# A change to a kernel

A Trainium2 kernel in Tile for eight cores. Each change is traced through the code before it is run; then its result is given, and at the end why.

## The inputs

From the reference program:

~~~python
kernel_name = 'mk_adj_preln_d1_adj_r2_ddd8a1'
~~~

The reference program's inputs, by name, type and shape, before any split over the cores:

~~~text
x: bfloat16 [64, 128, 128]
adj: bfloat16 [64, 128, 128]
L0_gnn_w_se: bfloat16 [3, 128]
L0_gnn_b_se: bfloat16 [3]
L0_gnn_conv1_w: bfloat16 [128, 128, 1]
L0_gnn_bn1_g: bfloat16 [128]
L0_gnn_bn1_b: bfloat16 [128]
L0_gnn_bn1_m: bfloat16 [128]
L0_gnn_bn1_v: bfloat16 [128]
L0_gnn_conv2_w: bfloat16 [128, 128, 17]
L0_gnn_bn2_g: bfloat16 [128]
L0_gnn_bn2_b: bfloat16 [128]
L0_gnn_bn2_m: bfloat16 [128]
L0_gnn_bn2_v: bfloat16 [128]
L0_gnn_w_msg: bfloat16 [128, 128]
L0_gnn_b_msg: bfloat16 [128]
L0_gnn_w_ih: bfloat16 [384, 256]
L0_gnn_b_ih: bfloat16 [384]
L0_gnn_w_hh: bfloat16 [384, 128]
L0_gnn_b_hh: bfloat16 [384]
~~~

## The kernel

This version passes the check below.

~~~python
from contextlib import ExitStack
import concourse.bass as bass
import concourse.tile as tile
from concourse import mybir
from concourse.libnrt import PhysicalAddress
from concourse.replica_groups import get_dma_mask_from_physical, logical_to_physical_core_id
from concourse.masks import make_identity
BF = mybir.dt.bfloat16
F32 = mybir.dt.float32
AF = mybir.ActivationFunctionType
OP = mybir.AluOpType
ET = mybir.EngineType
EPS = 1e-5
NCORE = 8
G = 8
CH = 4
def input_shard_spec():
    s = ("core_a", "core_b", "hbm")
    return {"x": (s, None, None), "adj": (s, None, None)}
def kernel(tc, ins, outs):
    nc = tc.nc
    out = outs[0]
    p = "L0_gnn_"
    V, S, P, T = nc.vector, nc.scalar, nc.gpsimd, nc.tensor
    with tc.tile_pool(name="const", bufs=1) as cp, \
         tc.tile_pool(name="work", bufs=1) as wp, \
         tc.tile_pool(name="rot", bufs=5) as rp, \
         tc.tile_pool(name="ps", bufs=8, space=bass.MemoryType.PSUM) as pp, \
         ExitStack() as es:
        def ps(name, tag="ps", bufs=6):
            return pp.tile([128, 512], F32, tag=tag, bufs=bufs, name=name)
        def psb(name, tag="ps", bufs=6):
            return pp.tile([128, 1024], BF, tag=tag, bufs=bufs, name=name)
        wz = cp.tile([128, 512], BF, name="wz")
        epst = cp.tile([128, 1], F32, name="epst")
        junk = cp.tile([128, 2], F32, name="junk")
        V.memset(epst[:], EPS)
        V.memset(wz[:], 0.0)
        x_sb = wp.tile([128, CH, 2, 128], BF, name="x_sb")
        m_sb = wp.tile([128, CH, 2, 128], BF, name="m_sb")
        w2_sb = cp.tile([128, 128, 17], BF, name="w2_sb")
        w1_sb = cp.tile([128, 128], BF, name="w1_sb")
        wm_sb = cp.tile([128, 128], BF, name="wm_sb")
        wih_sb = cp.tile([128, 3, 256], BF, name="wih_sb")
        whh_sb = cp.tile([128, 3, 128], BF, name="whh_sb")
        wse_sb = cp.tile([3, 128], BF, name="wse_sb")
        bn = {(l, q): cp.tile([128, 1], BF, name=f"bn{l}{q}") for l in (1, 2) for q in "vgmb"}
        bih = cp.tile([128, 3], BF, name="bih")
        bhh = cp.tile([128, 3], BF, name="bhh")
        bmsg = cp.tile([128, 128], BF, name="bmsg")
        bse = cp.tile([128, 3], BF, name="bse")
        V.memset(bmsg[:], 0.0)
        iz = cp.tile([128, 128], BF, name="iz")
        ident = cp.tile([128, 128], BF, name="ident")
        V.memset(iz[:], 0.0)
        xv = ins["x"][:, :, :].rearrange("b n d -> (b n) d").rearrange("(c p j) d -> p c (j d)", c=CH, j=2)
        mv = ins["adj"][:, :, :].rearrange("b n d -> (b n) d").rearrange("(c p j) d -> p c (j d)", c=CH, j=2)
        col = lambda n: ins[p + n][:].rearrange("(k p) -> p k", p=128)
        def bnload(eng, l, q):
            eng.dma_start(out=bn[l, q][:], in_=col(f"bn{l}_{q}"))
        xf = x_sb[:].rearrange("p c j d -> p c (j d)")
        es.enter_context(tc.manual_schedule(engines={ET.PE, ET.Activation, ET.DVE, ET.Pool}))
        nc.sync.dma_start(out=xf[:, 0:2], in_=xv[:, 0:2])
        bnload(nc.scalar, 1, "v")
        bnload(nc.gpsimd, 1, "g")
        nc.sync.dma_start(out=w2_sb[:].rearrange("o c k -> o (c k)"), in_=ins[p + "conv2_w"][:, :, :].rearrange("o c k -> o (c k)"))
        S.activation(out=junk[:, 0:1], in_=epst[:], func=AF.Sqrt)
        nc.scalar.dma_start(out=w1_sb[:], in_=ins[p + "conv1_w"][:, :, :].rearrange("o c k -> o (c k)"))
        bnload(nc.gpsimd, 1, "m")
        nc.sync.dma_start(out=xf[:, 2:4], in_=xv[:, 2:4])
        bnload(nc.gpsimd, 1, "b")
        bnload(nc.scalar, 2, "v")
        bnload(nc.gpsimd, 2, "m")
        bnload(nc.scalar, 2, "g")
        bnload(nc.gpsimd, 2, "b")
        P.affine_select(out=ident[:], in_=iz[:], compare_op=OP.not_equal, fill=1.0, base=0, pattern=[[-1, 128]], channel_multiplier=1)
        nc.gpsimd.dma_start(out=bse[:], in_=ins[p + "b_se"][:].rearrange("(a d) -> a d", a=1).to_broadcast([128, 3]))
        nc.gpsimd.dma_start(out=bmsg[0:1, :], in_=ins[p + "b_msg"][:].rearrange("(a d) -> a d", a=1))
        nc.sync.dma_start(out=m_sb[:].rearrange("p c j d -> p c (j d)"), in_=mv)
        nc.sync.dma_start(out=wse_sb[:], in_=ins[p + "w_se"][:, :])
        nc.sync.dma_start(out=wm_sb[:], in_=ins[p + "w_msg"][:, :])
        nc.sync.dma_start(out=wih_sb[:], in_=ins[p + "w_ih"][:, :].rearrange("(k o) c -> o k c", o=128))
        nc.sync.dma_start(out=whh_sb[:], in_=ins[p + "w_hh"][:, :].rearrange("(k o) c -> o k c", o=128))
        nc.sync.dma_start(out=bih[:], in_=col("b_ih"))
        nc.sync.dma_start(out=bhh[:], in_=col("b_hh"))
        half = cp.tile([128, 128], BF, name="half")
        nhalf = cp.tile([128, 128], BF, name="nhalf")
        ones = cp.tile([128, 128], BF, name="ones")
        blk8 = cp.tile([128, G, 128], BF, name="blk8")
        lrT = wp.tile([128, 2, 128], BF, name="lrT")
        lnm = cp.tile([128, G, 16], BF, name="lnm")
        rnm = cp.tile([128, G, 16], BF, name="rnm")
        blk = cp.tile([128, G], BF, name="blk")
        bone = cp.tile([128, G], BF, name="bone")
        st = wp.tile([128, CH * 2, 6], F32, name="st")
        mv2 = wp.tile([128, CH * 2, 2], F32, name="mv2")
        sd = wp.tile([128, CH * 2], F32, name="sd")
        rstd = wp.tile([128, CH * 2], F32, name="rstd")
        nmr = wp.tile([128, CH * 2], F32, name="nmr")
        bsd = cp.tile([128, 2], F32, name="bsd")
        brs = cp.tile([128, 2], F32, name="brs")
        bsc = cp.tile([128, 2], F32, name="bsc")
        bsm = cp.tile([128, 2], F32, name="bsm")
        bbi = cp.tile([128, 2], F32, name="bbi")
        hrz = cp.tile([128, 2], F32, name="hrz")
        hrt = cp.tile([128, 2], F32, name="hrt")
        nb = cp.tile([128, 2], F32, name="nb")
        xn = wp.tile([128, CH, 2, 128], BF, name="xn")
        hT = wp.tile([128, 1024], BF, name="hT")
        h1 = wp.tile([128, 1024], BF, name="h1")
        xcT = wp.tile([128, 1024], BF, name="xcT")
        nmpT = wp.tile([128, 1024], BF, name="nmpT")
        wt = cp.tile([128, 11, 128], BF, name="wt")
        wseT = cp.tile([128, 3], BF, name="wseT")
        wE = cp.tile([128, 9, 128], BF, name="wE")
        wO = cp.tile([128, 10, 128], BF, name="wO")
        wD = cp.tile([128, 2, 9, 128], BF, name="wD")
        h1s = wp.tile([128, G, 64], BF, name="h1s")
        qb = wp.tile([128, 1024], BF, name="qb")
        hq = wp.tile([128, 1024], BF, name="hq")
        mT = wp.tile([128, G, 128], BF, name="mT")
        E = wp.tile([128, G, 128], BF, name="E")
        A = wp.tile([128, G, 128], BF, name="A")
        msg = wp.tile([128, G, 128], BF, name="msg")
        rT = wp.tile([128, G, 128], BF, name="rT")
        sq = wp.tile([128, G, 3], F32, name="sq")
        sqs = wp.tile([128, G], F32, name="sqs")
        V.memset(rnm[:], 0.0)
        V.memset(lnm[:], 0.0)
        V.memset(lnm[:, :, 3:5], -1.0)
        V.memset(rnm[:, :, 5:7], -1.0)
        V.memset(bone[:], 1.0)
        V.memset(ones[:], 0.0)
        V.memset(ones[0:1, :], 1.0)
        P.affine_select(out=bone[:], in_=bone[:], compare_op=OP.is_ge, fill=0.0, base=0, pattern=[[-16, G]], channel_multiplier=1)
        P.affine_select(out=blk[:], in_=bone[:], compare_op=OP.is_ge, fill=0.0, base=15, pattern=[[16, G]], channel_multiplier=-1)
        P.memset(wO[:, 0, :], 0.0)
        P.memset(wO[:, 9, :], 0.0)
        P.tensor_copy(out=blk8[:], in_=blk[:].unsqueeze(2).to_broadcast([128, G, 128]))
        def bst(i):
            V.bn_stats(out=st[:, i, :], in_=x_sb[:, i // 2, i % 2, :])
        def bag(i):
            V.bn_aggr(out=mv2[:, i, :], in_=st[:, i, :])
        def rs(a, b, part):
            sl = slice(a, b)
            if part == 0:
                S.activation(out=sd[:, sl], in_=mv2[:, sl, 1], func=AF.Sqrt, bias=epst[:], scale=1.0)
            elif part == 1:
                V.reciprocal(out=rstd[:, sl], in_=sd[:, sl])
            else:
                V.scalar_tensor_tensor(out=nmr[:, sl], in0=mv2[:, sl, 0], scalar=-1.0, in1=rstd[:, sl], op0=OP.mult, op1=OP.mult)
        def norm(i, eng):
            c, j = i // 2, i % 2
            if eng is V:
                V.tensor_scalar(out=xn[:, c, j, :], in0=x_sb[:, c, j, :], scalar1=mv2[:, i, 0:1],
                                scalar2=rstd[:, i:i + 1], op0=OP.subtract, op1=OP.mult)
            else:
                S.activation(out=xn[:, c, j, :], in_=x_sb[:, c, j, :], func=AF.Relu,
                             scale=rstd[:, i:i + 1], bias=nmr[:, i:i + 1])
        def xT(c):
            pt = psb(f"pxT{c}")
            ptv = pt[:, 0:256].rearrange("d (j q) -> d j q", j=2)
            for j in range(2):
                T.transpose(ptv[:, j, :], xn[:, c, j, :], ident[:])
            return ptv
        def xTev(c, ptv, eng):
            o = hT[:, c * 256:(c + 1) * 256].rearrange("d (q j) -> d q j", j=2)
            i = ptv.rearrange("d j q -> d q j")
            if eng is V:
                V.tensor_scalar(out=o, in0=i, scalar1=0.0, scalar2=None, op0=OP.max)
            else:
                S.activation(out=o, in_=i, func=AF.Relu)
        def conv1(c):
            pc = ps(f"pc1_{c}")
            T.matmul(pc[:, 0:256], wt[:, 0, :], hT[:, c * 256:(c + 1) * 256], start=True, stop=True)
            return pc
        def conv1ev(c, pc):
            S.activation(out=h1[:, c * 256:(c + 1) * 256].rearrange("c (g j n) -> c g j n", g=2, j=2),
                         in_=pc[:, 0:256].rearrange("c (g n j) -> c g j n", g=2, j=2), func=AF.Relu, scale=bsc[:, 0:1], bias=bbi[:, 0:1])
        def conv1b():
            pc = ps("pc1_23", tag="cv", bufs=2)
            T.matmul(pc[:], wt[:, 0, :], hT[:, 512:1024], start=True, stop=True)
            return pc
        def conv1bev(pc):
            S.activation(out=h1[:, 512:1024].rearrange("c (g j n) -> c g j n", g=4, j=2),
                         in_=pc[:].rearrange("c (g n j) -> c g j n", g=4, j=2), func=AF.Relu, scale=bsc[:, 0:1], bias=bbi[:, 0:1])
        def w2tr(pw, taps):
            for i, k in enumerate(taps):
                T.transpose(pw[:, i * 128:(i + 1) * 128], w2_sb[:, :, k], ident[:])
        pwz = ps("pwz", tag="cv", bufs=2)
        def warm(n, w=512):
            for t in range(n):
                T.matmul(pwz[:, 0:w], wz[:, 0:128], wz[:, 0:w], start=True, stop=True)
        def wev(dst, pw, n, eng):
            (V.tensor_copy if eng is V else S.copy)(out=dst, in_=pw[:, 0:n])
        h1v = h1[:].rearrange("c (g j n) -> c j g n", g=G, j=2)
        pc2 = {}
        PIECES = [(0, 0, 256), (1, 256, 256), (2, 512, 256), (3, 768, 128), (3, 896, 128)]
        def win(d):
            return max(0, -d), min(64, 64 - d)
        def yv(i):
            W = PIECES[i][2]
            return pc2[i][:, 0:W].rearrange("o (g n j) -> o j g n", j=2, n=64)
        def conv2d(a, b):
            if a == 0:
                pc2[0] = ps("pc2_0", tag="cv", bufs=2)
            y = yv(0)
            steps = [(k, None) for k in (4, 0, 1, 2, 3, 5, 6, 7)] + [(k, j) for k in range(8) for j in range(2)] + [(8, None)]
            for n in range(a, b):
                k, j = steps[n]
                if j is None:
                    lo, hi = win(k - 4)
                    T.matmul(y[:, :, :, lo:hi], wE[:, k, :], h1v[:, :, 0:2, lo + k - 4:hi + k - 4], start=(n == 0), stop=(n == len(steps) - 1))
                else:
                    d = k - 4 + j
                    lo, hi = win(d)
                    T.matmul(y[:, j, :, lo:hi], wO[:, k + 1, :], h1v[:, 1 - j, 0:2, lo + d:hi + d], start=False, stop=False)
        ORD = (4, 0, 1, 2, 3, 5, 6, 7, 8)
        p1 = {}
        def convsum(c):
            (P if c == 3 else V).tensor_tensor(out=h1s[:, 2 * c:2 * c + 2, :], in0=h1v[:, 0, 2 * c:2 * c + 2, :], in1=h1v[:, 1, 2 * c:2 * c + 2, :], op=OP.add)
        def convP(c):
            p1[c] = ps(f"p1_{c}") if c < 3 else ps(f"p1_{c}", tag="cv", bufs=2)
            pv = p1[c][:, 0:128].rearrange("o (g n) -> o g n", g=2)
            for k in ORD:
                lo, hi = win(k - 4)
                T.matmul(pv[:, :, lo:hi], wE[:, k, :], h1s[:, 2 * c:2 * c + 2, lo + k - 4:hi + k - 4], start=(k == 4), stop=(k == 8))
        def convq(c):
            sl = slice(c * 256, c * 256 + 256)
            S.activation(out=qb[:, sl].rearrange("o (n j) -> o n j", j=2), in_=p1[c][:, 0:128].unsqueeze(2).to_broadcast([128, 128, 2]),
                         func=AF.Identity, scale=bsc[:, 1:2], bias=bbi[:, 1:2])
        def convh(c):
            sl = slice(c * 256, c * 256 + 256)
            (P if c > 1 else V).tensor_tensor(out=hq[:, sl], in0=hT[:, sl], in1=qb[:, sl], op=OP.add)
        def convY(i, j):
            _, t0, W = PIECES[i]
            if j == 0:
                pc2[i] = ps(f"pc2_{i}", tag="cv", bufs=2)
            g0, gn = t0 // 128, W // 128
            for k in ORD:
                lo, hi = win(k - 4)
                T.matmul(yv(i)[:, j, :, lo:hi], wD[:, j, k, :], h1v[:, 1 - j, g0:g0 + gn, lo + k - 4:hi + k - 4], start=(k == 4), stop=(k == 8))
        xrt = {}
        def xr(i):
            _, t0, W = PIECES[i]
            xr = xrt[i] = rp.tile([128, 256], BF, name="xr")
            V.scalar_tensor_tensor(out=xr[:, 0:W], in0=pc2[i][:, 0:W], scalar=bsc[:, 1:2], in1=(hq if i else hT)[:, t0:t0 + W], op0=OP.mult, op1=OP.add)
        def xc(i):
            _, t0, W = PIECES[i]
            xr = xrt[i]
            if i:
                V.tensor_scalar(out=xcT[:, t0:t0 + W], in0=xr[:, 0:W], scalar1=0.0, scalar2=None, op0=OP.max)
            else:
                V.tensor_scalar(out=xcT[:, t0:t0 + W], in0=xr[:, 0:W], scalar1=bbi[:, 1:2], scalar2=0.0, op0=OP.add, op1=OP.max)
        def bnp(l, step):
            k = slice(l - 1, l)
            if step == 0:
                S.activation(out=bsd[:, k], in_=bn[l, "v"][:], func=AF.Sqrt, bias=epst[:], scale=1.0)
            elif step == 1:
                V.reciprocal(out=brs[:, k], in_=bsd[:, k])
            elif step == 2:
                V.tensor_tensor(out=bsc[:, k], in0=brs[:, k], in1=bn[l, "g"][:], op=OP.mult)
            elif step == 3:
                V.tensor_tensor(out=bsm[:, k], in0=bsc[:, k], in1=bn[l, "m"][:], op=OP.mult)
            else:
                V.tensor_tensor(out=bbi[:, k], in0=bn[l, "b"][:], in1=bsm[:, k], op=OP.subtract)
        warm(8)
        warm(1, 128)
        bst(0)
        bnp(1, 0)
        bst(1)
        bag(0)
        bst(2)
        bag(1)
        rs(0, 2, 0)
        bst(3)
        bag(2)
        rs(0, 2, 1)
        bag(3)
        rs(2, 4, 0)
        norm(0, V)
        norm(1, V)
        rs(2, 4, 1)
        bnp(1, 1)
        norm(2, V)
        bnp(1, 2)
        norm(3, V)
        t0 = xT(0)
        xTev(0, t0, S)
        pw1 = psb("pw1")
        T.transpose(pw1[:, 0:128], w1_sb[:], ident[:])
        pA = psb("pw2_a")
        w2tr(pA, range(0, 16, 2))
        bnp(1, 3)
        V.tensor_copy(out=wt[:, 0, :], in_=pw1[:, 0:128])
        bnp(1, 4)
        c0 = conv1(0)
        t1 = xT(1)
        pB0 = psb("pw2_b0")
        w2tr(pB0, range(1, 9, 2))
        pB1 = psb("pw2_b1")
        w2tr(pB1, [9, 11, 13, 15, 16])
        wev(wE[:, 0:8, :].rearrange("c k o -> c (k o)"), pA, 1024, V)
        conv1ev(0, c0)
        xTev(1, t1, S)
        bst(4)
        bst(5)
        bag(4)
        bst(6)
        bag(5)
        bst(7)
        bag(6)
        wev(wO[:, 1:5, :].rearrange("c k o -> c (k o)"), pB0, 512, S)
        V.tensor_copy(out=wO[:, 5:9, :].rearrange("c k o -> c (k o)"), in_=pB1[:, 0:512])
        bag(7)
        bnp(2, 0)
        rs(4, 8, 0)
        V.tensor_copy(out=wE[:, 8, :], in_=pB1[:, 512:640])
        for j in range(2):
            P.tensor_tensor(out=wD[:, j], in0=wO[:, 1 - j:10 - j, :], in1=wE[:], op=OP.subtract)
        bnp(2, 1)
        pmk = psb("pmk")
        pmv = pmk[:].rearrange("d (c j q) -> d c j q", c=CH, j=2)
        conv2d(0, 12)
        c1 = conv1(1)
        conv1ev(1, c1)
        for c in range(CH):
            for j in range(2):
                T.transpose(pmv[:, c, j, :], m_sb[:, c, j, :], ident[:])
        pwm = psb("pwm")
        T.transpose(pwm[:, 0:128], wm_sb[:], ident[:])
        T.transpose(pwm[:, 128:131], wse_sb[:], ident[0:3, 0:3])
        conv2d(12, 25)
        V.tensor_scalar(out=half[:], in0=ident[:], scalar1=0.5, scalar2=None, op0=OP.mult)
        V.tensor_scalar(out=nhalf[:], in0=ident[:], scalar1=-0.5, scalar2=None, op0=OP.mult)
        rs(4, 8, 1)
        rs(4, 8, 2)
        norm(4, V)
        norm(7, S)
        norm(5, V)
        norm(6, V)
        t2 = xT(2)
        t3 = xT(3)
        srcs = [w1_sb[:], wm_sb[:]] + [wih_sb[:, k, 0:128] for k in range(3)] + \
               [wih_sb[:, k, 128:256] for k in range(3)] + [whh_sb[:, k, :] for k in range(3)]
        def gatew(a, b):
            pw = psb(f"pwg{a}")
            for k in range(a, b):
                T.transpose(pw[:, (k - a) * 128:(k - a + 1) * 128], srcs[k], ident[:])
            return pw
        pg8 = gatew(8, 11)
        pg2 = gatew(2, 8)
        V.tensor_copy(out=wseT[:], in_=pwm[:, 128:131])
        convsum(1)
        bnp(2, 2)
        def mTev(c):
            o = mT[:, c * 2:c * 2 + 2, :].rearrange("m g n -> m (g n)").rearrange("m (q j) -> m q j", j=2)
            S.copy(out=o, in_=pmv[:, c].rearrange("m j q -> m q j"))
        for c in range(2):
            mTev(c)
        def mTev2():
            o = mT[:, 4:8, :].rearrange("m g n -> m (g n)").rearrange("m (c q j) -> m c j q", c=2, j=2)
            V.tensor_copy(out=o, in_=pmv[:, 2:4])
        xTev(2, t2, V)
        xTev(3, t3, S)
        S.activation(out=junk[:, 1:2], in_=epst[:], func=AF.Exp)
        V.tensor_copy(out=wt[:, 1, :], in_=pwm[:, 0:128])
        bnp(2, 3)
        wev(wt[:, 8:11, :].rearrange("c k o -> c (k o)"), pg8, 384, V)
        pse = ps("pse")
        psv = pse[:, 0:24].rearrange("m (g k) -> m g k", g=G)
        for g in range(G):
            T.matmul(psv[:, g, :], hT[:, g * 128:(g + 1) * 128], wseT[:], start=True, stop=True)
        c23 = conv1b()
        convP(1)
        sb = lnm[:, :, 0:3]
        V.tensor_tensor(out=sb, in0=psv, in1=bse[:].unsqueeze(1).to_broadcast([128, G, 3]), op=OP.add)
        bnp(2, 4)
        conv1bev(c23)
        V.tensor_tensor(out=sq[:], in0=sb, in1=sb, op=OP.mult)
        V.tensor_scalar(out=rnm[:, :, 0:3], in0=sb, scalar1=2.0, scalar2=None, op0=OP.mult)
        V.tensor_reduce(out=sqs[:], in_=sq[:], axis=mybir.AxisListType.X, op=OP.add)
        V.tensor_copy(out=rnm[:, :, 3], in_=sqs[:])
        V.tensor_copy(out=lnm[:, :, 5], in_=sqs[:])
        V.tensor_tensor(out=rnm[:, :, 4], in0=sqs[:], in1=rnm[:, :, 3], op=OP.subtract)
        V.tensor_tensor(out=lnm[:, :, 6], in0=sqs[:], in1=rnm[:, :, 3], op=OP.subtract)
        def message(h):
            pm = ps(f"pm{h}")
            T.matmul(pm[:], ones[:], bmsg[:].unsqueeze(1).to_broadcast([128, 4, 128]), start=True, stop=False)
            for g in range(4):
                T.matmul(pm[:, g * 128:(g + 1) * 128], hT[:, (h * 4 + g) * 128:(h * 4 + g + 1) * 128], wt[:, 1, :], start=False, stop=(g == 3))
            return pm
        def messageev(h, pm):
            S.activation(out=msg[:, h * 4:(h + 1) * 4, :].rearrange("m g d -> m (g d)"), in_=pm[:], func=AF.Relu)
        pm0 = message(0)
        wev(wt[:, 2:8, :].rearrange("c k o -> c (k o)"), pg2, 768, V)
        pl = psb("pl")
        T.transpose(pl[:, 0:128], lnm[:].rearrange("m g k -> m (g k)"), ident[:])
        T.transpose(pl[:, 128:256], rnm[:].rearrange("m g k -> m (g k)"), ident[:])
        pm1 = message(1)
        messageev(0, pm0)
        convq(1)
        messageev(1, pm1)
        convY(1, 0)
        V.tensor_copy(out=lrT[:].rearrange("r a n -> r (a n)"), in_=pl[:, 0:256])
        for h in range(2):
            V.tensor_tensor(out=rT[:, h * 4:h * 4 + 4, :], in0=lrT[:, 1:2, :].to_broadcast([128, 4, 128]),
                            in1=blk8[:, h * 4:h * 4 + 4, :], op=OP.mult)
        px = []
        for h in range(2):
            px.append(ps(f"px{h}"))
            T.matmul(px[h][:], lrT[:, 0, :], rT[:, h * 4:(h + 1) * 4, :].rearrange("r g n -> r (g n)"), start=True, stop=True)
        for h in range(2):
            S.activation(out=E[:, h * 4:(h + 1) * 4, :].rearrange("m g n -> m (g n)"), in_=px[h][:], func=AF.Exp)
        convsum(2)
        xr(0)
        convh(1)
        xc(0)
        def Aev(h):
            V.tensor_tensor(out=A[:, h * 4:h * 4 + 4, :], in0=mT[:, h * 4:h * 4 + 4, :], in1=E[:, h * 4:h * 4 + 4, :], op=OP.mult)
        convY(1, 1)
        convP(2)
        Aev(0)
        xr(1)
        mTev2()
        xc(1)
        Aev(1)
        P.tensor_tensor(out=hrt[:], in0=bih[:, 0:2], in1=bhh[:, 0:2], op=OP.add)
        P.tensor_copy(out=nb[:, 0:1], in_=bih[:, 2:3])
        P.tensor_copy(out=nb[:, 1:2], in_=bhh[:, 2:3])
        P.tensor_scalar(out=hrz[:], in0=hrt[:], scalar1=0.5, scalar2=None, op0=OP.mult)
        pn = {}
        def nmp(h):
            pn[h] = ps(f"pn{h}")
            for g in range(4):
                T.matmul(pn[h][:, g * 128:(g + 1) * 128], msg[:, h * 4 + g, :], A[:, h * 4 + g, :], start=True, stop=True)
        def nmpev(h):
            wev(nmpT[:, h * 512:(h + 1) * 512], pn[h], 512, S)
        ov = out[:, :, :].rearrange("b n d -> (b n) d").rearrange("(r c p j) d -> p c r (j d)", r=NCORE, c=CH, j=2)
        tot = sum(mask_to0(0, r)[1] for r in range(1, NCORE))
        own = [wp.tile([128, 256], BF, name=f"own{i}") for i in range(len(PIECES))]
        recv = [wp.tile([128, NCORE - 1, 256], BF, name=f"recv{i}") for i in range(len(PIECES))]
        cc = es.enter_context(tc.collective(replica_groups=[list(range(8))], shared_outs=[t[:] for t in recv], sems=len(PIECES)))
        L = {}
        TM = (3, 4)
        zw = {i: (rp.tile([128, 256], BF, name=f"zh{i}", bufs=1), rp.tile([128, 256], BF, name=f"w{i}", bufs=1)) for i in range(5)}
        nz = {i: rp.tile([128, 256], BF, name=f"nz{i}", bufs=1) for i in TM}
        for i in (3, 4):
            for t in zw[i] + (nz[i],):
                P.memset(t[:], 0.0)
        hb = wp.tile([128, 1024], BF, name="hb")
        phs = {}
        def ghid(h):
            ph = phs[h] = ps(f"ph{h}")
            T.matmul(ph[:], wt[:, 10, :], hT[:, h * 512:(h + 1) * 512], start=True, stop=True)
        def ghidev(h):
            ph = phs[h]
            S.activation(out=hb[:, h * 512:(h + 1) * 512], in_=ph[:], func=AF.Identity, bias=nb[:, 1:2])
        def geo(i):
            c, t0, W = PIECES[i]
            return c, W, slice(t0, t0 + W), slice(t0 - c * 256, t0 - c * 256 + W)
        def g_mm(i, q):
            c, W, sl, ol = geo(i)
            D = L.setdefault(i, {})
            if q == "R":
                for k in ("r", "z", "rg", "n", "zt"):
                    D[k] = rp.tile([128, 256], BF, name=k)
            pt = D["p" + q] = ps(f"p{q}{i}")
            if q == "N":
                T.matmul(pt[:, 0:W], wt[:, 4, :], xcT[:, sl], start=True, stop=False)
                if i in TM:
                    T.matmul(pt[:, 0:W], half[:], hb[:, sl], start=False, stop=False)
                T.matmul(pt[:, 0:W], wt[:, 7, :], nmpT[:, sl], start=False, stop=False)
            else:
                for k, (src, b) in enumerate(((hT, 8), (xcT, 2), (nmpT, 5))):
                    T.matmul(pt[:, 0:W], wt[:, b + (q == "Z"), :], src[:, sl], start=(k == 0), stop=(k == 2))
        def g_r(i):
            c, W, sl, ol = geo(i)
            S.activation(out=L[i]["r"][:, 0:W], in_=L[i]["pR"][:, 0:W], func=AF.Tanh, bias=hrz[:, 0:1], scale=0.5)
        def g_z(i):
            c, W, sl, ol = geo(i)
            S.activation(out=L[i]["z"][:, 0:W], in_=L[i]["pZ"][:, 0:W], func=AF.Tanh, bias=hrz[:, 1:2], scale=0.5)
        def g_rg(i):
            c, W, sl, ol = geo(i)
            if i in TM:
                V.tensor_tensor(out=L[i]["rg"][:, 0:W], in0=L[i]["r"][:, 0:W], in1=hb[:, sl], op=OP.mult)
                return
            V.scalar_tensor_tensor(out=L[i]["rg"][:, 0:W], in0=L[i]["r"][:, 0:W], scalar=1.0, in1=hb[:, sl], op0=OP.add, op1=OP.mult)
        def g_zh(i, eng):
            c, W, sl, ol = geo(i)
            z, zt, zh = L[i]["z"], L[i]["zt"], zw[i][0]
            if i in TM:
                V.tensor_tensor(out=zh[:, ol], in0=z[:, 0:W], in1=hT[:, sl], op=OP.mult)
            elif eng is P:
                P.tensor_tensor(out=zt[:, 0:W], in0=z[:, 0:W], in1=hT[:, sl], op=OP.mult)
                P.tensor_tensor(out=zh[:, ol], in0=zt[:, 0:W], in1=hT[:, sl], op=OP.add)
            else:
                V.scalar_tensor_tensor(out=zh[:, ol], in0=z[:, 0:W], scalar=1.0, in1=hT[:, sl], op0=OP.add, op1=OP.mult)
        def g_h(i):
            c, W, sl, ol = geo(i)
            T.matmul(L[i]["pN"][:, 0:W], half[:], L[i]["rg"][:, 0:W], start=False, stop=True)
        def nt(i):
            c, W, sl, ol = geo(i)
            return nz[i][:, ol] if i in TM else L[i]["n"][:, 0:W]
        def g_n(i):
            c, W, sl, ol = geo(i)
            S.activation(out=nt(i), in_=L[i]["pN"][:, 0:W], func=AF.Tanh, bias=nb[:, 0:1])
        def g_w(i):
            c, W, sl, ol = geo(i)
            if i in TM:
                V.tensor_tensor(out=zw[i][1][:, ol], in0=L[i]["z"][:, 0:W], in1=nt(i), op=OP.mult)
            else:
                V.scalar_tensor_tensor(out=zw[i][1][:, ol], in0=L[i]["z"][:, 0:W], scalar=1.0, in1=nt(i), op0=OP.subtract, op1=OP.mult)
        def g_o(i, xadd):
            c, W, sl, ol = geo(i)
            zh, w = zw[i]
            po = L[i]["po"] = ps(f"po{i}")
            par = lambda t, j: t.rearrange("d (q j) -> d q j", j=2)[:, :, j]
            if xadd:
                T.matmul(po[:, 0:256], ident[:], x_sb[:, c, :, :].rearrange("p j d -> p (j d)"), start=True, stop=False)
            terms = [(zh[:], half), (w[:], nhalf)]
            if i in TM:
                terms = [(hT[:, c * 256:c * 256 + 256], half), (zh[:], half), (nz[i][:], half), (w[:], nhalf)]
            for k, (t, f) in enumerate(terms):
                for j in range(2):
                    T.matmul(po[:, j * 128:(j + 1) * 128], par(t, j), f[:], start=(k == 0 and j == 0 and not xadd), stop=(k == len(terms) - 1 and j == 1), skip_group_check=not xadd)
        def g_own(i, eng):
            c, W, sl, ol = geo(i)
            pr = slice(ol.start // 2, ol.stop // 2)
            if eng is S:
                S.copy(out=own[i][pr, :], in_=L[i]["po"][pr, 0:256])
            else:
                V.tensor_tensor(out=own[i][pr, :], in0=L[i]["po"][pr, 0:256], in1=x_sb[pr, c, :, :].rearrange("p j d -> p (j d)"), op=OP.add)
        part = lambda i: slice((PIECES[i][1] - PIECES[i][0] * 256) // 2, (PIECES[i][1] - PIECES[i][0] * 256 + PIECES[i][2]) // 2)
        def send(ids, engines, owns=()):
            for arm in tc.SwitchCoreId(engines, n=128):
                rank = arm.logical % 8
                base = arm.logical - rank
                dst = logical_to_physical_core_id(base, arm.node_id_4)
                pa = PhysicalAddress.from_phys(dst, node_id=arm.node_id_4)
                assert pa.rid == arm.pa.rid
                mask = get_dma_mask_from_physical(arm.pa.phys, dst)
                if rank == 0 and 0 in ids:
                    cc.wait_entry_barrier(synchronizes=[t[:] for t in recv])
                for i in ids:
                    pr = part(i)
                    if rank == 0:
                        cc.wait_inc(cc.sems[i], tot, acquire=[recv[i][pr]])
                        nc.sync.dma_start(out=ov[pr, PIECES[i][0], 1:], in_=recv[i][pr])
                    else:
                        cc.remote_dma(recv[i][pr, rank - 1, :], own[i][pr, :], remote_sem=cc.sems[i],
                                      pid=pa.pnc, routing_id=pa.rid, dma_engine_mask=mask)
                if rank == 0:
                    for i in owns:
                        nc.scalar.dma_start(out=ov[part(i), PIECES[i][0], 0], in_=own[i][part(i), :])
        nmp(0)
        ghid(0)
        convY(2, 0)
        convq(2)
        nmpev(0)
        ghidev(0)
        convsum(3)
        convh(2)
        g_mm(0, 'R')
        g_mm(0, 'N')
        g_mm(0, 'Z')
        nmp(1)
        convY(2, 1)
        convP(3)
        g_mm(1, 'R')
        g_mm(1, 'N')
        g_mm(1, 'Z')
        g_r(0)
        g_z(0)
        nmpev(1)
        convq(3)
        g_r(1)
        g_rg(0)
        xr(2)
        xc(2)
        g_rg(1)
        g_zh(0, P)
        convh(3)
        g_h(0)
        ghid(1)
        convY(3, 0)
        convY(3, 1)
        convY(4, 0)
        convY(4, 1)
        g_mm(2, 'R')
        g_mm(2, 'N')
        g_mm(2, 'Z')
        g_n(0)
        g_z(1)
        ghidev(1)
        g_r(2)
        g_w(0)
        xr(3)
        xc(3)
        g_zh(1, P)
        g_o(0, False)
        g_h(1)
        g_mm(3, 'R')
        g_mm(3, 'N')
        g_mm(3, 'Z')
        g_n(1)
        g_z(2)
        g_r(3)
        g_own(0, V)
        xr(4)
        xc(4)
        g_rg(2)
        g_w(1)
        g_rg(3)
        send([0], [ET.Pool, ET.SP])
        g_zh(2, P)
        g_h(2)
        g_mm(4, 'R')
        g_mm(4, 'N')
        g_mm(4, 'Z')
        g_o(1, True)
        g_h(3)
        g_n(2)
        g_z(3)
        g_r(4)
        g_n(3)
        g_z(4)
        g_own(1, S)
        g_zh(3, V)
        g_w(2)
        g_rg(4)
        g_zh(4, V)
        g_o(2, False)
        g_h(4)
        g_n(4)
        g_own(2, V)
        g_w(3)
        g_w(4)
        g_o(3, True)
        g_o(4, True)
        g_own(3, S)
        g_own(4, S)
        send([1, 2, 3, 4], [ET.Pool, ET.SP, ET.Activation], owns=range(5))
def mask_to0(base, r):
    m = get_dma_mask_from_physical(logical_to_physical_core_id(base + r, 0), logical_to_physical_core_id(base, 0))
    return m, bin(m).count("1")
~~~

## The check

Each version is built for the chip and then run in the instruction-level simulator with its race detector on. The run must end, and the outputs must be finite and agree with the reference within bounds. A version can fail by a data race, a semaphore race, a deadlock, NaN or inf, wrong values, a read of memory that it has not written, or a refusal by the build. The simulator fills memory that was never written with NaN and refuses most reads of bytes that still belong to an earlier tile. Tile gives a tile its slot at its first write; tiles of one tag take their slots in the order in which the code first writes them, while other ready work may be reordered; a deadlock over slots is found when the kernel is built.

## Change 1, to the kernel above

~~~diff
--- before.py
+++ after.py
@@ -217,8 +217,8 @@
                     T.matmul(y[:, j, :, lo:hi], wO[:, k + 1, :], h1v[:, 1 - j, 0:2, lo + d:hi + d], start=False, stop=False)
         ORD = (4, 0, 1, 2, 3, 5, 6, 7, 8)
         p1 = {}
-        def convsum(c):
-            (P if c == 3 else V).tensor_tensor(out=h1s[:, 2 * c:2 * c + 2, :], in0=h1v[:, 0, 2 * c:2 * c + 2, :], in1=h1v[:, 1, 2 * c:2 * c + 2, :], op=OP.add)
+        def convsum(c, eng=V):
+            eng.tensor_tensor(out=h1s[:, 2 * c:2 * c + 2, :], in0=h1v[:, 0, 2 * c:2 * c + 2, :], in1=h1v[:, 1, 2 * c:2 * c + 2, :], op=OP.add)
         def convP(c):
             p1[c] = ps(f"p1_{c}") if c < 3 else ps(f"p1_{c}", tag="cv", bufs=2)
             pv = p1[c][:, 0:128].rearrange("o (g n) -> o g n", g=2)
@@ -229,9 +229,9 @@
             sl = slice(c * 256, c * 256 + 256)
             S.activation(out=qb[:, sl].rearrange("o (n j) -> o n j", j=2), in_=p1[c][:, 0:128].unsqueeze(2).to_broadcast([128, 128, 2]),
                          func=AF.Identity, scale=bsc[:, 1:2], bias=bbi[:, 1:2])
-        def convh(c):
+        def convh(c, eng=V):
             sl = slice(c * 256, c * 256 + 256)
-            (P if c > 1 else V).tensor_tensor(out=hq[:, sl], in0=hT[:, sl], in1=qb[:, sl], op=OP.add)
+            eng.tensor_tensor(out=hq[:, sl], in0=hT[:, sl], in1=qb[:, sl], op=OP.add)
         def convY(i, j):
             _, t0, W = PIECES[i]
             if j == 0:
@@ -434,15 +434,15 @@
             pn[h] = ps(f"pn{h}")
             for g in range(4):
                 T.matmul(pn[h][:, g * 128:(g + 1) * 128], msg[:, h * 4 + g, :], A[:, h * 4 + g, :], start=True, stop=True)
-        def nmpev(h):
-            wev(nmpT[:, h * 512:(h + 1) * 512], pn[h], 512, S)
+        def nmpev(h, eng):
+            wev(nmpT[:, h * 512:(h + 1) * 512], pn[h], 512, eng)
         ov = out[:, :, :].rearrange("b n d -> (b n) d").rearrange("(r c p j) d -> p c r (j d)", r=NCORE, c=CH, j=2)
         tot = sum(mask_to0(0, r)[1] for r in range(1, NCORE))
         own = [wp.tile([128, 256], BF, name=f"own{i}") for i in range(len(PIECES))]
         recv = [wp.tile([128, NCORE - 1, 256], BF, name=f"recv{i}") for i in range(len(PIECES))]
         cc = es.enter_context(tc.collective(replica_groups=[list(range(8))], shared_outs=[t[:] for t in recv], sems=len(PIECES)))
         L = {}
-        TM = (3, 4)
+        TM = (2, 3, 4)
         zw = {i: (rp.tile([128, 256], BF, name=f"zh{i}", bufs=1), rp.tile([128, 256], BF, name=f"w{i}", bufs=1)) for i in range(5)}
         nz = {i: rp.tile([128, 256], BF, name=f"nz{i}", bufs=1) for i in TM}
         for i in (3, 4):
@@ -490,7 +490,7 @@
             c, W, sl, ol = geo(i)
             z, zt, zh = L[i]["z"], L[i]["zt"], zw[i][0]
             if i in TM:
-                V.tensor_tensor(out=zh[:, ol], in0=z[:, 0:W], in1=hT[:, sl], op=OP.mult)
+                eng.tensor_tensor(out=zh[:, ol], in0=z[:, 0:W], in1=hT[:, sl], op=OP.mult)
             elif eng is P:
                 P.tensor_tensor(out=zt[:, 0:W], in0=z[:, 0:W], in1=hT[:, sl], op=OP.mult)
                 P.tensor_tensor(out=zh[:, ol], in0=zt[:, 0:W], in1=hT[:, sl], op=OP.add)
@@ -554,92 +554,92 @@
                     for i in owns:
                         nc.scalar.dma_start(out=ov[part(i), PIECES[i][0], 0], in_=own[i][part(i), :])
         nmp(0)
+        convq(2)
         ghid(0)
         convY(2, 0)
-        convq(2)
-        nmpev(0)
+        nmpev(0, S)
+        convh(2, P)
+        g_mm(0, 'R')
         ghidev(0)
-        convsum(3)
-        convh(2)
-        g_mm(0, 'R')
+        convsum(3, V)
+        ghid(1)
+        g_mm(0, 'Z')
+        g_r(0)
+        ghidev(1)
         g_mm(0, 'N')
-        g_mm(0, 'Z')
+        g_rg(0)
+        g_mm(1, 'R')
+        g_z(0)
+        g_h(0)
+        convY(2, 1)
+        g_r(1)
+        g_zh(0, P)
+        g_n(0)
+        g_mm(1, 'Z')
+        g_rg(1)
         nmp(1)
-        convY(2, 1)
+        xr(2)
+        g_z(1)
         convP(3)
-        g_mm(1, 'R')
+        g_w(0)
+        nmpev(1, S)
+        xc(2)
+        g_o(0, False)
+        g_zh(1, V)
+        convq(3)
         g_mm(1, 'N')
-        g_mm(1, 'Z')
-        g_r(0)
-        g_z(0)
-        nmpev(1)
-        convq(3)
-        g_r(1)
-        g_rg(0)
-        xr(2)
-        xc(2)
-        g_rg(1)
-        g_zh(0, P)
-        convh(3)
-        g_h(0)
-        ghid(1)
+        g_own(0, V)
+        g_h(1)
         convY(3, 0)
+        g_n(1)
+        convY(4, 0)
+        send([0], [ET.Pool, ET.SP])
+        convh(3, P)
         convY(3, 1)
-        convY(4, 0)
+        g_w(1)
+        g_mm(2, 'R')
+        xr(3)
+        g_o(1, False)
         convY(4, 1)
-        g_mm(2, 'R')
+        g_r(2)
+        xc(3)
+        g_own(1, V)
+        g_mm(2, 'Z')
+        g_rg(2)
         g_mm(2, 'N')
-        g_mm(2, 'Z')
-        g_n(0)
-        g_z(1)
-        ghidev(1)
-        g_r(2)
-        g_w(0)
-        xr(3)
-        xc(3)
-        g_zh(1, P)
-        g_o(0, False)
-        g_h(1)
+        xr(4)
+        g_z(2)
+        g_h(2)
+        xc(4)
         g_mm(3, 'R')
+        g_mm(3, 'Z')
+        g_zh(2, V)
+        g_n(2)
+        g_mm(4, 'R')
+        g_r(3)
+        g_w(2)
+        g_o(2, True)
+        g_z(3)
+        g_rg(3)
+        g_r(4)
+        g_zh(3, P)
         g_mm(3, 'N')
-        g_mm(3, 'Z')
-        g_n(1)
-        g_z(2)
-        g_r(3)
-        g_own(0, V)
-        xr(4)
-        xc(4)
-        g_rg(2)
-        g_w(1)
-        g_rg(3)
-        send([0], [ET.Pool, ET.SP])
-        g_zh(2, P)
-        g_h(2)
-        g_mm(4, 'R')
+        g_h(3)
+        g_own(2, S)
+        g_rg(4)
+        g_mm(4, 'Z')
         g_mm(4, 'N')
-        g_mm(4, 'Z')
-        g_o(1, True)
-        g_h(3)
-        g_n(2)
-        g_z(3)
-        g_r(4)
         g_n(3)
+        g_h(4)
         g_z(4)
-        g_own(1, S)
-        g_zh(3, V)
-        g_w(2)
-        g_rg(4)
+        g_w(3)
+        g_o(3, False)
+        g_n(4)
         g_zh(4, V)
-        g_o(2, False)
-        g_h(4)
-        g_n(4)
-        g_own(2, V)
-        g_w(3)
         g_w(4)
-        g_o(3, True)
-        g_o(4, True)
-        g_own(3, S)
-        g_own(4, S)
+        g_o(4, False)
+        g_own(3, V)
+        g_own(4, V)
         send([1, 2, 3, 4], [ET.Pool, ET.SP, ET.Activation], owns=range(5))
 def mask_to0(base, r):
     m = get_dma_mask_from_physical(logical_to_physical_core_id(base + r, 0), logical_to_physical_core_id(base, 0))
~~~

### Trace

1. Hunks, in order.
 - `convsum(c, eng=V)`: the engine becomes an argument; touches `h1s`, `h1v`.
 - `convh(c, eng=V)`: the same for `hq`, `hT`, `qb`.
 - `nmpev(h, eng)`: `eng` has no default; touches `pn`, `nmpT`.
 - `TM = (2, 3, 4)`: piece 2 takes the tanh-term path; a new tile `nz2`, [128, 256] BF, 512 B per partition.
 - `g_zh`: in the `TM` arm, `V` becomes `eng`.
 - The tail: reorders all calls; changes engines and `xadd` flags; touches tags "ps" (6) and "cv" (2).

2. Do the signatures match every call? Untouched callers are `convsum(1)`, `convsum(2)` and `convh(1)`. The old rules gave V for all three, and so does the default. The tail has `nmpev(0, S)`, `nmpev(1, S)`, `convsum(3, V)`, `convh(2, P)` and `convh(3, P)`. `wev` with S takes `S.copy`. The names resolve.

3. Is piece 2's algebra consistent? With t for the tanh of z, the wanted value is 0.5h + 0.5th + 0.5n - 0.5tn.
 - `g_zh` gives t·hT and `g_w` gives t·n.
 - `terms` is hT·half, zh·half, nz·half, w·nhalf, which is exact.
 - For the gate, `g_rg` gives r·hb, `g_h` multiplies it by half, and `g_mm(2, 'N')` adds `half[:]` times `hb[:, sl]`, giving 0.5(1+r)hb.
 All four functions test `i in TM`, so no half-converted piece remains.

4. Memsets still run only `for i in (3, 4)`. Is `nz2` read unwritten? `PIECES[2]` is (2, 512, 256), so `ol` is 0:256 and `g_n(2)` writes every column. `zh2` and `w2` are likewise whole. Pieces 3 and 4 have `ol` 0:128 and 128:256, and their other halves are still zeroed by `P.memset(t[:], 0.0)`. No NaN enters the matmuls of `g_o`.

5. Does any read precede its write in the new order?
 - Piece 0: `nmpev(0)` and `xc(0)` come before `g_mm(0,'R')`; `ghidev(0)` and `g_r(0)` before `g_rg(0)`; `g_mm(0,'N')` before `g_h(0)`; `g_z(0)`, `g_n(0)` and `g_zh(0, P)` before `g_w(0)` and `g_o(0)`.
 - Piece 1: `g_r(1)` before `g_rg(1)`; `g_z(1)` before `g_zh(1, V)`; `g_mm(1,'N')`, `g_h(1)`, `g_n(1)`, `g_w(1)`, `g_o(1)`, `g_own(1)` in that order.
 - Piece 2: `convq(2)`, `convh(2, P)`, `convY(2,1)`, `xr(2)`, `xc(2)` and `nmpev(1)` all come before `g_mm(2,'R')`; `ghidev(1)`, which fills `hb[512:1024]`, comes before `g_rg(2)`.
 - Pieces 3 and 4: `convsum(3)`, `convP(3)`, `convq(3)`, `convh(3, P)`, `xr(3)`, `xc(3)`, then `g_mm(3,'R')`. `convY(4,1)` comes before `xr(4)`, and `xc(4)` before `g_mm(4,'R')`.
 Every piece calls 'R' first, so the `D` entries exist when 'Z' and 'N' run. `g_h`, `g_n`, `g_w`, `g_o` and `g_own` each occur once for all five.

6. Can tag "ps" deadlock with engines held in code order? First writes are p1_2, pn0, ph0, pR0, ph1, pZ0, pN0, pR1, pZ1, pn1, po0, pN1, pR2, po1, pZ2, pN2, pR3, pZ3, pR4, po2, pN3, pZ4, pN4, po3, po4. For each it is enough that the tiles up to the one six earlier are released.
 - For pN0 that is `convq(2)`, the second call; for pR1 `nmpev(0)`, pZ1 `ghidev(0)`, pn1 `g_r(0)`, po0 `ghidev(1)`, pN1 `g_z(0)`.
 - For pR2 it is `g_n(0)`, po1 `g_r(1)`, pZ2 `g_z(1)`, pN2 `nmpev(1)`, pR3 `g_own(0, V)`, pZ3 `g_n(1)`.
 - For pR4 it is `g_r(2)`, po2 `g_own(1, V)`, pN3 `g_z(2)`, pZ4 `g_n(2)`, pN4 `g_r(3)`, po3 `g_z(3)`, po4 `g_r(4)`.
 Each releasing call is written above its allocating call. All edges point backward in code, so no cycle forms.

7. Tag "cv": the order is pc2_1, pc2_2, p1_3, pc2_3, pc2_4. p1_3 follows pc2_1's reader `xr(1)`. pc2_3 needs `xr(2)`, written before `convY(3, 0)`. pc2_4 needs `convq(3)`, written before `convY(4, 0)`. `xr(3)` later needs `convY(3, 1)`, which takes no slot.

8. Do interleaved groups spoil each other's PSUM bits? The Trainium skill's page on PSUM says a starting matmul clears bits over its whole bank. pN0 is opened, then pR1 starts in another bank before `g_h(0)`; live tiles do not share a bank. In pc2_3, `convY(3, 1)` starts only after `convY(3, 0)` has finished its group, so cleared bits cost nothing; `convY(4, 0)` between them is in its own bank. In `g_o(3, False)` the sole start is k=0, j=0; columns 128:256 find clear bits, are overwritten at k=0 and accumulate afterwards over three matmuls.

9. Is x added exactly once per piece? Pieces 0, 1, 3 and 4 use False with V, whose `g_own` adds `x_sb`. Piece 2 uses True with S, a plain copy. For piece 4 the slice is partitions 64:128 on `own`, `po` and `x_sb` alike, so both inputs begin in one quadrant. V reads one PSUM tensor and one SBUF tensor, within the skill's limit of one PSUM input.

10. Is each Pool operand legal? `convh(2/3, P)` and `g_zh(3, P)` have only SBUF operands (`hT`, `qb`, `hq`, `z`, `zh3`). The PSUM reads remain on S and V.

11. `send([0])` occupies Pool before `convh(3, P)`; can Pool wait there on something behind it? `own0` comes from `g_own(0, V)`, which needs `g_o(0)`, whose Pool input `g_zh(0, P)` is before the send. V's earlier items `xr(2)` and `xc(2)` need `convh(2, P)`, also before it. On rank 0, `wait_inc` depends on peers' piece 0, and each peer's piece 0 needs no Pool work after its send. Which engine holds `wait_inc` is not printed, but either placement only delays `convh(3, P)`. The last send follows every `g_own`, on both engines now used.

12. Space grows by 512 B; PSUM tags are unchanged at 6 + 2 banks. The `xr` tag holds five slots for five pieces.

13. Weighing: nothing found fails. The riskiest new access is the read of all 256 columns of `nz[2]`, which no memset covers; `S.activation(out=nt(i), ...)` with W = 256 closes it. The next risk is Pool's send ahead of `convh(3, P)`, closed by `g_zh(0, P)` and `convh(2, P)` standing before it. The forecast is that the version passes.

Verdict before the run: it passes the check (chance of passing: 88 in 100).

### Result

The version passed the check.

## Why change 1 passed

A near version read memory that it had not written, or went out of bounds:

~~~text
concourse.bass_interp.WorkerFailure: Worker process crashed during simulation: 3 (exit code 1)
Worker 3 raised RuntimeError: Attempt to read data for sbuf tensor w2_496 (id: 90) accessed memory that's uninitialized
~~~

From that version to this one:

~~~diff
--- before.py
+++ after.py
@@ -618,6 +618,6 @@
         g_mm(4, 'R')
         g_r(3)
+        g_w(2)
         g_o(2, True)
-        g_w(2)
         g_z(3)
         g_rg(3)
@@ -633,10 +633,10 @@
         g_h(4)
         g_z(4)
+        g_w(3)
         g_o(3, False)
-        g_w(3)
         g_n(4)
         g_zh(4, V)
+        g_w(4)
         g_o(4, False)
-        g_w(4)
         g_own(3, V)
         g_own(4, V)
~~~

The easiest place to break is the order of `g_w` and `g_o` for the `TM` pieces. With `TM = (2, 3, 4)`, `g_o(2, True)` reads `zh[:]`, `nz[i][:]` and `w[:]` in full, yet the memset loop is still `for i in (3, 4)`. Piece 2's `w` therefore has one writer, `g_w(2)`, whose `ol` is 0:256.

The new order puts `g_w(2)` directly above `g_o(2, True)`. The code traces a read against the writes made before it, so the write must stand above the read. `g_zh(2, V)` and `g_n(2)` are above both.

The near version had `g_o(2, True)` first. Its message names `sbuf tensor w2_496` as uninitialized, which is piece 2's `w2`. The second hunk has the same inversion for `g_o(3, False)` and `g_o(4, False)`. There the message would not arise, because `P.memset(t[:], 0.0)` filled `w3` and `w4`. Those pieces would likely have dropped the t·n term and given finite wrong values (not run).

The earlier kernel was protected by `g_w(2)` standing above `g_o(2, False)` and by `g_w(3)` and `g_w(4)` above `g_o(3, True)`.

On a chip. No chip run of this version is shown, and a pass in the simulator leaves that open.

The trace in hindsight. The forecast was right, but the deciding order was never traced. Step 4 settled that the writes cover all 256 columns, not that they come first. Step 5 ended piece 2 at `g_rg(2)` and pieces 3 and 4 at their 'R' matmuls. It then said `g_w` and `g_o` "each occur once", a count the near version also meets. Step 13 named `nz[2]`, while the near run broke on `w2`. Step 3 miscounted when it said that four functions test `i in TM`: six do, `g_mm`, `g_rg`, `g_zh`, `nt`, `g_w` and `g_o`, though all six follow the one tuple, so its conclusion holds.

Step 11 guessed at what is not printed: "either placement only delays `convh(3, P)`". By default `wait_inc` only declares a count and holds no engine, so it delays nothing on Pool. The slot lists of steps 6 and 7 recount correctly, and the passing build settles the doubt about slot deadlock.

To carry over. When a change reorders a software pipeline and moves a piece to a path with more operands, check for each piece that every operand's writer stands above its reader in the code. Check also whether a memset covers that piece, since a prefilled tile would hide the same inversion as wrong values.
